# A change to a kernel

A Trainium2 kernel in raw Bass. Each change is traced through the code before it is run; then its result is given, and at the end why.

## The inputs

From the reference program:

~~~python
kernel_name = 'mk_adaln_ffn_d2_seqx_r4_f29fa9'
~~~

The reference program's inputs, by name, type and shape:

~~~text
x: float32 [8, 256, 1024]
condB_thresholds: float32 [8]
condB_deltas: float32 [8]
condB_zeropoints: float32 [8]
itok_B_0_2: int32 [8]
L0_ffn_router_w: float32 [4, 1024]
L0_ffn_A: float32 [4, 16, 1024]
L0_ffn_B: float32 [4, 1024, 16]
L1_cond_W: float32 [1024, 1024]
L1_cond_lora_A: float32 [5, 1024, 32]
L1_cond_lora_B_w: float32 [1024, 32]
L1_ffn_gate: float32 [8, 16]
L1_ffn_kernel: float32 [1024, 1024]
L1_ffn_bias: float32 [1024]
L1_ffn_lora_A: float32 [16, 32, 1024]
L1_ffn_lora_B: float32 [16, 1024, 32]
L1_ffn_lora_A_shared: float32 [32, 1024]
L1_ffn_lora_B_shared: float32 [1024, 32]
~~~

## The kernel

This version passes the check below. Parts that the changes do not touch are left out, as marked.

~~~python
import numpy as np
import concourse.bass as bass
from concourse import mybir
F32 = mybir.dt.float32
F32R = mybir.dt.float32r
I16 = mybir.dt.int16
I32 = mybir.dt.int32
U8 = mybir.dt.uint8
ALU = mybir.AluOpType
ACT = mybir.ActivationFunctionType
AX = mybir.AxisListType.X
P = 128
BATCH = 8
TOK = 256
TT = TOK // P
D = 1024
KT = D // P
G = 8
E, R0 = 4, 16
ER = E * R0
RT = ER + E
R = 32
NL = 16
RG = P // NL
NG = R // RG
LAB = 5
HALF = D // 2
HALVES = 2
STEPS = HALVES * KT
BG = P // R
# ... lines 31 to 33 left out
LORA1 = 0.5
def build(nc, a, out_t, itok):
    arena = [(nc.sbuf_base + 31) // 32 * 32]
    def place(name, shape, dt, at=None, after=0):
        size = int(np.prod(shape[1:])) * mybir.dt.size(dt)
        size = (size + 31) // 32 * 32
        if at is None:
            at = arena[0]
            arena[0] += size
        t = nc.alloc_sbuf_tensor_at(name, shape, dt, offset=at + after)
        return t[:], at
    p_hi, _ = place("p_hi", [P, HALVES, KT, HALF], F32R)
    p_lo, p_lo_at = place("p_lo", [P, HALVES, KT, HALF], F32R)
    p_hi_at = p_lo_at - HALVES * KT * HALF * 4
    half_bytes = KT * HALF * 4
    val, _ = place("val", [P, 3, KT, TOK], F32)
    absx, _ = place("absx", [P, KT, TOK], F32)
    level, _ = place("level", [P, 2, KT, TOK], I16)
    inside, _ = place("inside", [P, 2, KT, TOK], U8)
    xq, _ = place("xq", [P, 2, KT, TOK], F32)
    xbuf, xbuf_at = place("xbuf", [P, 2, KT, TOK], F32)
    x1_hi, x1_at = place("x1_hi", [P, 2, KT, TOK], F32R)
    x1_lo, x1_lo_at = place("x1_lo", [P, 2, KT, TOK], F32R)
    ub, ub_at = place("ub", [P, 2, KT, 2 * R], F32)
    tb, tb_at = place("tb", [2 * R, 2, D], F32)
    uall, _ = place("uall", [P, BATCH, KT, R], F32)
# ... lines 60 to 66 stand in the diff
    par, _ = place("par", [P, 3, G], F32)
    thr, _ = place("thr", [P, G], F32)
    inv, _ = place("inv", [P, G], F32)
    shift, _ = place("shift", [P, G], F32)
    unshift, _ = place("unshift", [P, G], F32)
    width, _ = place("width", [P, G], F32)
    before, _ = place("before", [P, TT, E, E], F32)
    lg, _ = place("lg", [P, TT, E], F32)
    beats, _ = place("beats", [P, TT, E, E], F32)
    ties, _ = place("ties", [P, TT, E, E], F32)
    rank, _ = place("rank", [P, TT, E], F32)
    best, _ = place("best", [P, TT], F32)
    gap, _ = place("gap", [P, TT, E], F32)
# ... lines 80 to 86 stand in the diff
    gmix, _ = place("gmix", [P, BATCH, RG], F32)
    la, _ = place("la", [P, NG, D], F32, p_hi_at)
    lb, _ = place("lb", [P, NG, D], F32, p_lo_at)
    kst, _ = place("kst", [P, KT, HALF], F32, p_hi_at, half_bytes)
    aefft, _ = place("aefft", [P, KT, BATCH * R], F32, p_lo_at, half_bytes)
    alt, _ = place("alt", [P, BATCH // BG, D], F32, p_lo_at, half_bytes + KT * BATCH * R * 4)
    kp_hi, _ = place("kp_hi", [P, KT, HALF], F32R, x1_at)
    kp_lo, _ = place("kp_lo", [P, KT, HALF], F32R, x1_lo_at)
    w_bytes = KT * P * 4
    w_hi = [place(f"w_hi{i}", [P, KT, P], F32R, xbuf_at, 2 * i * w_bytes)[0] for i in range(2)]
    w_lo = [place(f"w_lo{i}", [P, KT, P], F32R, xbuf_at, (2 * i + 1) * w_bytes)[0] for i in range(2)]
    wst, _ = place("wst", [P, KT, P], F32, ub_at)
# ... lines 99 to 116 stand in the diff
    ub_in = [sem("ub_in0"), sem("ub_in1")]
    tb_in = [sem("tb_in0"), sem("tb_in1")]
    t_stored, v_stored = [sem("t_stored0"), sem("t_stored1")], sem("v_stored")
# ... lines 120 to 126 stand in the diff
    kfull, k_sum, kp_hi_made, kp_lo_made = sem("kfull"), sem("k_sum"), sem("kp_hi_made"), sem("kp_lo_made")
    w_hi_made, w_lo_made = sem("w_hi_made"), sem("w_lo_made")
    ufull, u_made = sem("ufull"), sem("u_made")
    ofull, p_hi_made, ofree = sem("ofull"), sem("p_hi_made"), sem("ofree")
    abs_made, levels_made, raised = sem("abs_made"), sem("levels_made"), sem("raised")
    valued, masked, merged, q_made = sem("valued"), sem("masked"), sem("merged"), sem("q_made")
    mid_made, gate_step, gap_made, exp_made = sem("mid_made"), sem("gate_step"), sem("gap_made"), sem("exp_made")
    mg_made, mgt_full, mgt_made = sem("mg_made"), sem("mgt_full"), sem("mgt_made")
    dfull, x1_made, x1_hi_made, x1_lo_made = sem("dfull"), sem("x1_made"), sem("x1_hi_made"), sem("x1_lo_made")
# ... lines 136 to 156 stand in the diff
    k_v = a["k"].rearrange("(o p) (h c) -> h p o c", p=P, c=HALF)
# ... lines 158 to 200 stand in the diff
                sp.wait_ge(ufull, min(n, KT))
                sp.dma_start(wst, w_v[n % KT]).then_inc(w_in, 16)
                if n == 1:
                    sp.wait_ge(kp_hi_made, KT)
                    sp.wait_ge(kp_lo_made, KT)
                    sp.wait_ge(vfull, 1)
                    sp.dma_start(kst, k_v[1]).then_inc(k_in, 16)
                if n == KT + 1:
                    sp.wait_ge(v_made, HALVES)
                    for b in range(BATCH):
                        sp.dma_start(t_dram[b, R:2 * R], tst[3 * R:4 * R, 0]).then_inc(v_stored, 16)
                if n == KT + 2:
                    for s in range(2):
# ... lines 214 to 274 stand in the diff
                    act.wait_ge(ofull, n - 1)
                nc.scalar.activation(w_hi[n % 2], wst, ACT.Copy).then_inc(w_hi_made, 1)
            def kp_split(h):
                for o in range(KT):
                    act.wait_ge(k_sum, h * KT + o + 1)
                    if h == 1 and o == 0:
                        act.wait_ge(ofull, KT)
                    nc.scalar.activation(kp_hi[:, o], kst[:, o], ACT.Copy).then_inc(kp_hi_made, 1)
            def v_rows(h):
                act.wait_ge(vfull, h + 1)
                nc.scalar.activation(tst[3 * R:4 * R, 0, h * HALF:(h + 1) * HALF], misc[3 * R:4 * R], ACT.Copy,
                                     scale=LORA1).then_inc(v_made, 1)
            def gate_exp(c):
                act.wait_ge(gap_made, c + 1)
# ... lines 289 to 421 stand in the diff
                    dve.wait_ge(ofull, n - 1)
                nc.vector.tensor_tensor(w_lo[n % 2], wst, w_hi[n % 2].bitcast(F32), ALU.subtract).then_inc(w_lo_made, 1)
            def k_add(h):
                for o in range(KT):
                    dve.wait_ge(kfull, h * KT + o + 1)
                    nc.vector.tensor_tensor(kst[:, o], sbank[o % 2], kst[:, o], ALU.add).then_inc(k_sum, 1)
            def kp_lo_part(h):
                for o in range(KT):
                    dve.wait_ge(kp_hi_made, h * KT + o + 1)
                    nc.vector.tensor_tensor(kp_lo[:, o], kst[:, o], kp_hi[:, o].bitcast(F32), ALU.subtract).then_inc(kp_lo_made, 1)
            dve.wait_ge(consts_in, 16 * N_CONST)
            nc.vector.tensor_tensor(gmix, gate_rep.unsqueeze(2).to_broadcast([P, BATCH, RG]),
                                    gsel.unsqueeze(1).to_broadcast([P, BATCH, RG]), ALU.mult).then_inc(gmix_made, 1)
            nc.vector.max(thr, par[:, 0])
            nc.vector.reciprocal(inv, par[:, 1])
            nc.vector.tensor_scalar(width, par[:, 1], LEVELS, None, ALU.mult)
            nc.vector.tensor_tensor(shift, par[:, 1], par[:, 2], ALU.mult).then_inc(table_step, 1)
            dve.wait_ge(table_step, 1)
            nc.vector.tensor_scalar(unshift, shift, -1.0, None, ALU.mult).then_inc(tables, 1)
            GATE_STEPS = 10
            def gate(c):
                done = [0]
                def then(ins):
                    done[0] += 1
                    ins.then_inc(gate_step, 1)
                    dve.wait_ge(gate_step, c * GATE_STEPS + done[0])
                mid = midbank[:, 0:TT * RT].rearrange("p (t m) -> p t m", t=TT)
                dve.wait_ge(mid_made, c + 1)
                then(nc.vector.tensor_copy(lg, mid[:, :, ER:RT]))
                then(nc.vector.reduce_max(best, lg, AX))
                nc.vector.tensor_tensor(gap, lg, best.unsqueeze(2).to_broadcast([P, TT, E]), ALU.subtract).then_inc(gap_made, 1)
                mine = lg.unsqueeze(3).to_broadcast([P, TT, E, E])
                other = lg.unsqueeze(2).to_broadcast([P, TT, E, E])
                then(nc.vector.tensor_tensor(ties, other, mine, ALU.is_equal))
                then(nc.vector.tensor_tensor(ties, ties, before, ALU.mult))
                then(nc.vector.tensor_tensor(beats, other, mine, ALU.is_gt))
                then(nc.vector.tensor_tensor(beats, beats, ties, ALU.add))
                then(nc.vector.reduce_sum(rank, beats, AX))
                dve.wait_ge(exp_made, c + 1)
                then(nc.vector.scalar_tensor_tensor(gates, rank, TOP_K, expo, ALU.is_lt, ALU.mult))
                then(nc.vector.reduce_sum(total, gates, AX))
                then(nc.vector.reciprocal(total, total))
                nc.vector.scalar_tensor_tensor(gates, gates, LORA0, total.unsqueeze(2).to_broadcast([P, TT, E]),
                                               ALU.mult, ALU.mult).then_inc(gate_scaled, 1)
# ... lines 466 to 500 stand in the diff
                nc.vector.tensor_tensor(p_lo[:, h, i], obank[n % RING], p_hi[:, h, i].bitcast(F32), ALU.subtract).then_inc(ofree, 1)
                if n == KT - 1:
# ... lines 503 to 604 stand in the diff
                        mm(sbank[i % 2][:, 0:BATCH * R], wst[:, o], aefft[:, o], start=o == 0, stop=False)
                    for q in range(BATCH // BG):
                        last = mm(sbank[i % 2][:, q * P:(q + 1) * P], alt[:, q, i * P:(i + 1) * P], cbd[:, q],
                                  start=False, stop=q == BATCH // BG - 1)
                    last.then_inc(ufull, 1)
# ... lines 610 to 616 stand in the diff
                        pe.wait_ge(kp_lo_made, h * KT + o + 1)
                    mm(obank[n % RING], w_hi[n % 2][:, o], kp_hi[:, o], start=o == 0, stop=False)
                    mm(obank[n % RING], w_hi[n % 2][:, o], kp_lo[:, o], start=False, stop=False)
                    last = mm(obank[n % RING], w_lo[n % 2][:, o], kp_hi[:, o], start=False, stop=o == KT - 1)
# ... lines 621 to 645 stand in the diff
                    for k in range(KT):
                        mm(o, p_hi[:, h, k, at:at + P], x1_hi[:, s, k], start=k == 0, stop=False)
                        mm(o, p_hi[:, h, k, at:at + P], x1_lo[:, s, k], start=False, stop=False)
                        mm(o, p_lo[:, h, k, at:at + P], x1_hi[:, s, k], start=False, stop=False)
                    mm(o, ident, x1_hi[:, s, j], start=False, stop=False)
# ... lines 651 to 668 stand in the diff
    v = {k: np.asarray(x) for k, x in inputs.items()}
    c = np.ascontiguousarray
    i4, i16 = np.arange(E), np.arange(P)
    before = np.broadcast_to((i4[None, :] < i4[:, None]).astype(np.float32), (P, TT, E, E))
    arrays = {
        "xt": c(v["x"].reshape(BATCH * TOK, D).T),
        "par": c(np.broadcast_to(np.stack([v["condB_thresholds"], v["condB_deltas"], v["condB_zeropoints"]]), (P, 3, G))),
        "ra": c(np.concatenate([v["L0_ffn_A"].reshape(ER, D), v["L0_ffn_router_w"]]).reshape(RT, KT, P).transpose(2, 1, 0)),
        "ber": c(v["L0_ffn_B"].transpose(0, 2, 1).reshape(ER, D)),
# ... lines 678 to 681 left out
        "la": c(v["L1_ffn_lora_A"].transpose(1, 0, 2).reshape(NG, P, D).transpose(1, 0, 2)),
        "lb": c(v["L1_ffn_lora_B"].transpose(2, 0, 1).reshape(NG, P, D).transpose(1, 0, 2)),
        "gate_rep": c(np.tile(v["L1_ffn_gate"].T, (RG, 1))),
        "bw": c(np.tile(v["L1_cond_lora_B_w"].reshape(KT, P, R).transpose(1, 0, 2), (1, 1, BG))),
        "al": c(v["L1_cond_lora_A"].reshape(LAB, KT, P, R).transpose(0, 2, 1, 3)),
        "alt": c(v["L1_cond_lora_A"].transpose(0, 2, 1)),
        "bias": c(v["L1_ffn_bias"].reshape(KT, P).T),
        "gsel": (i16[:, None] // NL == np.arange(RG)[None, :]).astype(np.float32),
        "bdmask": (i16[:, None] // R == i16[None, :] // R).astype(np.float32),
        "ident": np.eye(P, dtype=np.float32),
        "before": c(before),
        "itok": c(v["itok_B_0_2"].reshape(1, BATCH)),
    }
    nc = bacc.Bacc("TRN2", target_bir_lowering=False, num_devices=1)
    aps = {k: nc.dram_tensor(f"{k}_in", x.shape, mybir.dt.from_np(x.dtype), kind="ExternalInput").ap() for k, x in arrays.items()}
    out_t = nc.dram_tensor("out_t", (D, BATCH * TOK), F32, kind="ExternalOutput").ap()
    itok = aps.pop("itok")
    build(nc, aps, out_t, itok)
    r = run_bass_kernel_spmd(nc, [{f"{k}_in": x for k, x in arrays.items()}], core_ids=[0])
    return c(r.results[0]["out_t"].T).reshape(BATCH, TOK, D)
~~~

## The check

Each version is built for the chip and then run in the instruction-level simulator with its race detector on. The run must end, and the outputs must be finite and agree with the reference within bounds. A version can fail by a data race, a semaphore race, a deadlock, NaN or inf, wrong values, a read of memory that it has not written, or a refusal by the build. The simulator fills memory that was never written with NaN and refuses most reads of bytes that still belong to an earlier tile.

## Change 1, to the kernel above

~~~diff
--- before.py
+++ after.py
@@ -60,7 +60,7 @@
     ra, _ = place("ra", [P, KT, RT], F32)
     ber, _ = place("ber", [ER, D], F32)
     mg, _ = place("mg", [P, TT, ER], F32)
-    mgt, mgt_at = place("mgt", [ER, TOK], F32)
+    mgt, mgt_at = place("mgt", [ER, 2, TOK], F32)
     zt, zt_at = place("zt", [2 * R, TOK], F32)
     ident, _ = place("ident", [P, P], F32R)
     bias, _ = place("bias", [P, KT], F32)
@@ -80,7 +80,6 @@
     expo, _ = place("expo", [P, TT, E], F32)
     gates, _ = place("gates", [P, TT, E], F32)
     total, _ = place("total", [P, TT], F32)
-    idle, _ = place("idle", [P, 1], F32)
     itok_sb, _ = place("itok_sb", [1, BATCH], I32)
     gate_rep, _ = place("gate_rep", [P, BATCH], F32)
     gsel, _ = place("gsel", [P, RG], F32)
@@ -99,18 +98,18 @@
     ident_raw, _ = place("ident_raw", [P, P], F32, zt_at)
     tst, _ = place("tst", [P, 2, D], F32, tb_at)
     bw, _ = place("bw", [P, KT, P], F32)
-    cbd, _ = place("cbd", [P, BATCH // BG, P], F32)
+    cbd, _ = place("cbd", [P, BATCH // BG, P], F32, mgt_at, TOK * 4)
     bdmask, _ = place("bdmask", [P, P], F32, mgt_at)
     assert arena[0] <= nc.sbuf_usable_end, (arena[0], nc.sbuf_usable_end)
     t_dram = nc.dram_tensor("t_dram", (BATCH, 2 * R, D), F32).ap()
     bank = [nc.alloc_psum_tensor(f"bank{i}", [P, HALF], F32)[:] for i in range(8)]
     obank, sbank = bank[0:4], bank[4:6]
     zbank, midbank = bank[6], bank[7]
-    misc = zbank
+    misc, cbank = zbank, midbank
     mgbank = midbank[:, HALF // 2:HALF]
     sem = nc.alloc_semaphore
-    consts_in, lora_in, lb_in, shared_in, itok_in, alt_in, ra_in = (
-        sem(n) for n in ("consts_in", "lora_in", "lb_in", "shared_in", "itok_in", "alt_in", "ra_in"))
+    consts_in, lora_in, lb_in, shared_in, bw_in, itok_in, alt_in, ra_in = (
+        sem(n) for n in ("consts_in", "lora_in", "lb_in", "shared_in", "bw_in", "itok_in", "alt_in", "ra_in"))
     xq_in = [sem("xq_in0"), sem("xq_in1")]
     k_in, w_in = sem("k_in"), sem("w_in")
     xbuf_in = [sem("xbuf_in0"), sem("xbuf_in1")]
@@ -120,7 +119,7 @@
     out_stored = [sem("out_stored0"), sem("out_stored1")]
     ident_made = sem("ident_made")
     tables, table_step, gmix_made = sem("tables"), sem("table_step"), sem("gmix_made")
-    sfull, sfree = sem("sfull"), sem("sfree")
+    afull, afree, tfull = sem("afull"), sem("afree"), sem("tfull")
     cfull, cbd_made = sem("cfull"), sem("cbd_made")
     vfull, v_made = sem("vfull"), sem("v_made")
     t_made = sem("t_made")
@@ -136,21 +135,30 @@
     gate_scaled = sem("gate_scaled")
     zfull, zt_made = sem("zfull"), sem("zt_made")
     PAIRS = KT // 2
-    RINGS = BATCH - 2
     RING = len(obank)
     N_CONST = 7
-    AHEAD = [(0, 0), (0, 1)]
-    TAKEN = [1, 2, 1, 2, 1, 1, 1, 1, 1, 0, 1, 0, 1, 1, 0, 0]
-    MID0 = 5
-    order = [(c, g) for c in range(2) for g in range(G)][len(AHEAD):]
-    GROUPS = [[order.pop(0) for _ in range(m)] for m in TAKEN]
-    assert not order
+    AHEAD = 5
+    TAKEN = [2, 1, 2, 1, 2, 1, 2, 1, 1, 1, 1, 1, 1, 1, 0, 1] + [0 if i % 5 == 4 else 1 for i in range(50)]
+    ORDER = [(c, g) for c in range(BATCH) for g in range(G)]
+    SLOTS = STEPS + BATCH * KT
+    TAKEN += [0] * (SLOTS - len(TAKEN))
+    assert AHEAD + sum(TAKEN) == len(ORDER)
+    starts = [AHEAD + sum(TAKEN[:i]) for i in range(SLOTS + 1)]
+    GROUPS = [ORDER[starts[i]:starts[i + 1]] for i in range(SLOTS)] + [[]]
+    DONE = [max(i for i in range(SLOTS) if (c, G - 1) in GROUPS[i]) for c in range(BATCH)]
+    MID = {d + 1: c for c, d in enumerate(DONE)}
+    GATE = {d + 2: c for c, d in enumerate(DONE)}
+    TURN = {d + 4: c for c, d in enumerate(DONE)}
+    OUT = {d + 5: c for c, d in enumerate(DONE)}
+    LAYER0 = [[0, 1, 4, 6]] * (BATCH - 2) + [[KT - 1] * PAIRS, []]
+    def pairs_after(b, j):
+        return [p for p, at in enumerate(LAYER0[b]) if at == j]
+    def slot(b, j):
+        return STEPS + b * KT + j
     def acc(c):
         return c % 2
     def turn(c, g):
         return acc(c) if g == 0 else 2 if g % 2 else 1 - acc(c)
-    def of_batch(t, u, ahead):
-        return 2 * t + u + ahead, (u + ahead) % 2, t + (u + ahead) // 2
     x_v = a["xt"].rearrange("(k p) t -> p k t", p=P)
     out_v = out_t.rearrange("(k p) t -> p k t", p=P)
     w_v = a["w"].rearrange("(o p) (i c) -> i p o c", p=P, c=P)
@@ -158,43 +166,41 @@
     with nc.allow_non_contiguous_dma(reason="rows of 1 KB and small constants"), nc.Block() as block:
         @block.gpsimd
         def _(pool):
-            for c in range(2):
-                pool.dma_start(xq[:, c], x_v[:, :, c * TOK:(c + 1) * TOK]).then_inc(xq_in[c], 16)
-            with pool.Fori(0, RINGS // 2) as t:
-                for u in range(2):
-                    c, s, k = of_batch(t, u, 2)
+            for c in range(BATCH):
+                if c >= 2:
                     pool.wait_ge(levels_made, (c - 1) * G)
-                    pool.dma_start(xq[:, s], x_v[:, :, bass.ds(c * TOK, TOK)]).then_inc(xq_in[s], 16)
+                    pool.wait_ge(abs_made, c - 1)
+                pool.dma_start(xq[:, c % 2], x_v[:, :, c * TOK:(c + 1) * TOK]).then_inc(xq_in[c % 2], 16)
         @block.sync
         def _(sp):
             for dst, name in ((par, "par"), (gate_rep, "gate_rep"), (gsel, "gsel"), (bdmask, "bdmask"), (ident_raw, "ident"),
                               (before, "before"), (bias, "bias")):
                 sp.dma_start(dst, a[name]).then_inc(consts_in, 16)
-            sp.dma_start(la, a["la"]).then_inc(lora_in, 16)
             sp.dma_start(tst[2 * R:3 * R, 0], a["as"]).then_inc(shared_in, 16)
             sp.dma_start(tst[2 * R:3 * R, 1], a["bst"]).then_inc(shared_in, 16)
             sp.dma_start(kst, k_v[0]).then_inc(k_in, 16)
-            sp.dma_start(bw, a["bw"]).then_inc(shared_in, 16)
+            sp.dma_start(la, a["la"]).then_inc(lora_in, 16)
             sp.dma_start(itok_sb, itok).then_inc(itok_in, 16)
+            sp.dma_start(bw, a["bw"]).then_inc(bw_in, 16)
             sp.dma_start(wst, w_v[0]).then_inc(w_in, 16)
             sp.dma_start(lb, a["lb"]).then_inc(lb_in, 16)
             sp.dma_start(ra, a["ra"]).then_inc(ra_in, 16)
             sp.dma_start(ber, a["ber"]).then_inc(ra_in, 16)
             sp.wait_ge(itok_in, 16)
+            label = [sp.value_load(itok_sb[0:1, b:b + 1], min_val=0, max_val=LAB - 1) for b in range(BATCH)]
             for b in range(BATCH):
-                row = sp.value_load(itok_sb[0:1, b:b + 1], min_val=0, max_val=LAB - 1)
                 sp.dma_start(alt[b % BG * R:(b % BG + 1) * R, b // BG],
-                             a["alt"][bass.ds(row, 1)].rearrange("o r i -> (o r) i")).then_inc(alt_in, 16)
+                             a["alt"][bass.ds(label[b], 1)].rearrange("o r i -> (o r) i")).then_inc(alt_in, 16)
             for g in range(NG):
                 sp.wait_ge(t_made, 2 * (g + 1))
                 for b in range(BATCH):
                     sp.dma_start(t_dram[b, g * RG:(g + 1) * RG], tst[b * RG:(b + 1) * RG, g % 2]).then_inc(t_stored[g % 2], 16)
-            def adapters(b, s):
-                sp.dma_start(ub[:, s, :, 0:R], uall[:, bass.ds(b, 1)].rearrange("p o k r -> p (o k) r")).then_inc(ub_in[s], 16)
-                row = sp.value_load(itok_sb[0:1, bass.ds(b, 1)], min_val=0, max_val=LAB - 1)
-                sp.dma_start(ub[:, s, :, R:2 * R], a["al"][bass.ds(row, 1)].rearrange("o p k r -> p (o k) r")).then_inc(ub_in[s], 16)
-            def rows(b, s):
-                sp.dma_start(tb[:, s], t_dram[bass.ds(b, 1)].rearrange("o r d -> (o r) d")).then_inc(tb_in[s], 16)
+            def adapters(b):
+                s = b % 2
+                sp.dma_start(ub[:, s, :, 0:R], uall[:, b]).then_inc(ub_in[s], 16)
+                sp.dma_start(ub[:, s, :, R:2 * R], a["al"][bass.ds(label[b], 1)].rearrange("o p k r -> p (o k) r")).then_inc(ub_in[s], 16)
+            def rows(b):
+                sp.dma_start(tb[:, b % 2], t_dram[b]).then_inc(tb_in[b % 2], 16)
             for n in range(1, STEPS):
                 sp.wait_ge(w_hi_made, n)
                 sp.wait_ge(w_lo_made, n)
@@ -214,61 +220,62 @@
                         sp.wait_ge(t_stored[s], 16 * BATCH * NG // 2)
                     sp.wait_ge(v_stored, 16 * BATCH)
                     for b in range(2):
-                        rows(b, b)
+                        rows(b)
             sp.wait_ge(w_hi_made, STEPS)
             sp.wait_ge(w_lo_made, STEPS)
             sp.wait_ge(u_made, KT)
             for b in range(2):
-                adapters(b, b)
+                adapters(b)
             for b in range(2):
                 sp.wait_ge(ofull, STEPS - 1 + b)
                 sp.dma_start(xbuf[:, b], x_v[:, :, b * TOK:(b + 1) * TOK]).then_inc(xbuf_in[b], 16)
-            def store(b, s):
+            for b in range(BATCH):
+                if b + 2 < BATCH:
+                    sp.wait_ge(ofull, STEPS + (b + 1) * KT)
+                    adapters(b + 2)
+                    rows(b + 2)
                 sp.wait_ge(ofree, STEPS + (b + 1) * KT)
-                sp.dma_start(out_v[:, :, bass.ds(b * TOK, TOK)], xbuf[:, s]).then_inc(out_stored[s], 16)
-            with sp.Fori(0, RINGS // 2) as t:
-                for u in range(2):
-                    b, s, k = of_batch(t, u, 0)
-                    sp.wait_ge(ofull, STEPS + (b + 1) * KT)
-                    adapters(b + 2, s)
-                    rows(b + 2, s)
-                    store(b, s)
-                    sp.wait_ge(out_stored[s], 16 * (k + 1))
-                    sp.dma_start(xbuf[:, s], x_v[:, :, bass.ds((b + 2) * TOK, TOK)]).then_inc(xbuf_in[s], 16)
-            for b in range(RINGS, BATCH):
-                store(b, b % 2)
+                sp.dma_start(out_v[:, :, b * TOK:(b + 1) * TOK], xbuf[:, b % 2]).then_inc(out_stored[b % 2], 16)
+                if b + 2 < BATCH:
+                    sp.wait_ge(out_stored[b % 2], 16 * (b // 2 + 1))
+                    sp.dma_start(xbuf[:, b % 2], x_v[:, :, (b + 2) * TOK:(b + 3) * TOK]).then_inc(xbuf_in[b % 2], 16)
             for s in range(2):
                 sp.wait_ge(out_stored[s], 16 * BATCH // 2)
         @block.scalar
         def _(act):
-            def magnitude(c, s, k):
-                act.wait_ge(xq_in[s], 16 * (k + 1))
-                if not (isinstance(c, int) and c == 0):
+            def magnitude(c):
+                if c:
                     act.wait_ge(q_made, c)
-                nc.scalar.activation(absx, xq[:, s], ACT.Abs).then_inc(abs_made, 1)
-            def levels(c, s, g):
-                if g >= 2:
+                nc.scalar.activation(absx, xq[:, c % 2], ACT.Abs).then_inc(abs_made, 1)
+            def levels(c, g):
+                if g == 0:
+                    act.wait_ge(xq_in[c % 2], 16 * (c // 2 + 1))
+                if c * G + g >= 2:
                     act.wait_ge(raised, c * G + g - 1)
-                elif not (isinstance(c, int) and c == 0):
-                    act.wait_ge(raised, c * G + g - 1)
-                nc.scalar.activation(level[:, g % 2], xq[:, s], ACT.Copy, scale=inv[:, g:g + 1]).then_inc(levels_made, 1)
-            def raise_levels(c, s, g):
+                nc.scalar.activation(level[:, g % 2], xq[:, c % 2], ACT.Copy, scale=inv[:, g:g + 1]).then_inc(levels_made, 1)
+            def raise_levels(c, g):
                 act.wait_ge(levels_made, c * G + g + 1)
-                first = isinstance(c, int) and c == 0
-                if g == 2 and not first:
+                if c and g == 2:
                     act.wait_ge(mid_made, c)
                 elif g >= 3:
                     act.wait_ge(merged, c * (G - 1) + g - 2)
-                elif g == 1 and not first:
+                elif c and g == 1:
                     act.wait_ge(merged, c * (G - 1))
-                elif g == 0 and not first:
+                elif c and g == 0:
                     act.wait_ge(merged, c * (G - 1) - 1)
-                nc.scalar.activation(val[:, turn(s, g)], level[:, g % 2], ACT.Relu, bias=shift[:, g:g + 1],
+                nc.scalar.activation(val[:, turn(c, g)], level[:, g % 2], ACT.Relu, bias=shift[:, g:g + 1],
                                      scale=par[:, 1, g:g + 1]).then_inc(raised, 1)
-            def quant(c, s, k, g):
+            def quant(c, g):
+                if c == 0 and g == 0:
+                    levels(0, 0)
+                    magnitude(0)
                 if g + 1 < G:
-                    levels(c, s, g + 1)
-                raise_levels(c, s, g)
+                    levels(c, g + 1)
+                elif c + 1 < BATCH:
+                    levels(c + 1, 0)
+                raise_levels(c, g)
+                if c and g == 0:
+                    magnitude(c)
             def weight_hi(n):
                 act.wait_ge(w_in, 16 * (n + 1))
                 if n >= 2:
@@ -289,133 +296,116 @@
                 nc.scalar.activation(expo, gap, ACT.Exp).then_inc(exp_made, 1)
             def gated_out(c):
                 act.wait_ge(mgt_full, c + 1)
-                if not (isinstance(c, int) and c == 0):
-                    act.wait_ge(dfull, c * PAIRS)
-                nc.scalar.activation(mgt, mgbank[0:ER, 0:TOK], ACT.Copy).then_inc(mgt_made, 1)
-            def prologue_quant(c, g):
-                if g == 0:
-                    act.wait_ge(xq_in[c], 16)
-                    levels(c, c, 0)
-                quant(c, c, 0, g)
-                if g == 0 and c:
-                    magnitude(c, c, 0)
+                if c >= 2:
+                    act.wait_ge(dfull, (c - 1) * PAIRS)
+                nc.scalar.activation(mgt[:, c % 2], mgbank[0:ER, 0:TOK], ACT.Copy).then_inc(mgt_made, 1)
+            def gated_steps(k):
+                if k in OUT:
+                    gated_out(OUT[k])
+                if k in GATE:
+                    gate_exp(GATE[k])
+            def x1_part(c, p):
+                act.wait_ge(x1_made, c * PAIRS + p + 1)
+                if c >= 2:
+                    act.wait_ge(ofull, STEPS + (c - 1) * KT)
+                pair = slice(2 * p, 2 * p + 2)
+                nc.scalar.activation(x1_hi[:, c % 2, pair], xbuf[:, c % 2, pair], ACT.Copy).then_inc(x1_hi_made, 1)
+            def rows_out(n):
+                g, h = divmod(n, HALVES)
+                act.wait_ge(tfull, n + 1)
+                if g >= 2 and h == 0:
+                    act.wait_ge(t_stored[g % 2], 16 * BATCH * (g // 2))
+                nc.scalar.activation(tst[0:2 * R, g % 2, h * HALF:(h + 1) * HALF], obank[n % RING][0:2 * R],
+                                     ACT.Copy).then_inc(t_made, 1)
             act.wait_ge(tables, 1)
             nc.scalar.activation(ident, ident_raw, ACT.Copy).then_inc(ident_made, 1)
-            magnitude(0, 0, 0)
-            for o in range(KT):
-                act.wait_ge(sfull, o + 1)
-                nc.scalar.activation(aefft[:, o].rearrange("p (b g r) -> p b g r", b=BATCH, g=NG),
-                                     sbank[o % 2][:, 0:BATCH * R].rearrange("p (g b r) -> p b g r", g=NG, b=BATCH),
-                                     ACT.Copy).then_inc(sfree, 1)
-                if o == KT // 2:
-                    prologue_quant(*AHEAD[0])
-            prologue_quant(*AHEAD[1])
+            quant(*ORDER[0])
             kp_split(0)
             weight_hi(0)
+            quant(*ORDER[1])
+            for m in range(KT // 2):
+                act.wait_ge(afull, m + 1)
+                for i in range(2):
+                    last = nc.scalar.activation(
+                        aefft[:, 2 * m + i].rearrange("p (b g r) -> p b g r", b=BATCH, g=NG),
+                        obank[m][:, i * BATCH * R:(i + 1) * BATCH * R].rearrange("p (g b r) -> p b g r", g=NG, b=BATCH), ACT.Copy)
+                last.then_inc(afree, 1)
+            quant(*ORDER[2])
             for n in range(NG * HALVES):
-                g, h = divmod(n, HALVES)
-                act.wait_ge(sfull, KT + n + 1)
-                if g >= 2 and h == 0:
-                    act.wait_ge(t_stored[g % 2], 16 * BATCH * (g // 2))
-                nc.scalar.activation(tst[0:2 * R, g % 2, h * HALF:(h + 1) * HALF], sbank[n % 2][0:2 * R],
-                                     ACT.Copy).then_inc(t_made, 1)
+                rows_out(n)
+                if n == NG:
+                    quant(*ORDER[3])
+            quant(*ORDER[4])
             v_rows(0)
             for c, g in GROUPS[0]:
-                prologue_quant(c, g)
+                quant(c, g)
             for n in range(STEPS):
                 h, i = divmod(n, KT)
-                for c, g in GROUPS[n + 1] if n + 1 < STEPS else []:
-                    prologue_quant(c, g)
+                for c, g in GROUPS[n + 1]:
+                    quant(c, g)
                 if h == 0:
                     act.wait_ge(ufull, i + 1)
                     nc.scalar.activation(uall[:, :, i], sbank[i % 2][:, 0:BATCH * R].rearrange("p (b r) -> p b r", b=BATCH),
                                          ACT.Copy).then_inc(u_made, 1)
                 if n + 1 < STEPS:
                     weight_hi(n + 1)
-                if n == KT + 1:
-                    gate_exp(0)
-                if n == KT + 3:
-                    gated_out(0)
+                gated_steps(n)
                 act.wait_ge(ofull, n + 1)
                 nc.scalar.activation(p_hi[:, h, i], obank[n % RING], ACT.Copy).then_inc(p_hi_made, 1)
                 if n == KT - 1:
                     kp_split(1)
                     v_rows(1)
-            def x1_part(c, s, p):
-                act.wait_ge(x1_made, c * PAIRS + p + 1)
-                if not (isinstance(c, int) and c < 2):
-                    act.wait_ge(ofull, STEPS + (c - 1) * KT)
-                nc.scalar.activation(x1_hi[:, s, 2 * p:2 * p + 2], xbuf[:, s, 2 * p:2 * p + 2], ACT.Copy).then_inc(x1_hi_made, 1)
-            TAKES = [[], [0], [1, 2], [3], [4, 5], [6], [7], []]
-            def batch(t, u, quants, follows):
-                b, s, _ = of_batch(t, u, 0)
-                n, ns, _ = of_batch(t, u, 1)
-                c, cs, ck = of_batch(t, u, 2)
-                if quants:
-                    act.wait_ge(xq_in[cs], 16 * (ck + 1))
-                    levels(c, cs, 0)
-                    quant(c, cs, ck, 0)
+            for p in range(PAIRS):
+                x1_part(0, p)
+            TAKES = [[], [0], [1], [2], [3], [4], [5], [6, 7]]
+            for b in range(BATCH):
                 for j in range(KT):
                     if j == 0:
                         act.wait_ge(zfull, b + 1)
-                        if not (isinstance(b, int) and b == 0):
+                        if b:
                             act.wait_ge(ofull, STEPS + b * KT)
                         nc.scalar.activation(zt, zbank[0:2 * R, 0:TOK], ACT.Copy).then_inc(zt_made, 1)
-                        if quants:
-                            magnitude(c, cs, ck)
-                        if follows:
-                            gate_exp(n)
-                    if quants and j + 1 < G:
-                        quant(c, cs, ck, j + 1)
-                    if follows:
-                        if j == 2:
-                            gated_out(n)
-                        if 3 <= j < 3 + PAIRS:
-                            x1_part(n, ns, j - 3)
+                    for c, g in GROUPS[slot(b, j) + 1]:
+                        quant(c, g)
                     for m in TAKES[j]:
                         act.wait_ge(ofull, STEPS + b * KT + m + 1)
-                        nc.scalar.activation(xbuf[:, s, m], obank[m % RING][:, 0:TOK], ACT.Identity,
+                        nc.scalar.activation(xbuf[:, b % 2, m], obank[m % RING][:, 0:TOK], ACT.Identity,
                                              bias=bias[:, m:m + 1]).then_inc(ofree, 1)
-            for p in range(PAIRS):
-                x1_part(0, 0, p)
-            with act.Fori(0, RINGS // 2) as t:
-                for u in range(2):
-                    batch(t, u, True, True)
-            batch(RINGS // 2, 0, False, True)
-            batch(RINGS // 2, 1, False, False)
+                    gated_steps(slot(b, j))
+                    for p in pairs_after(b, j - 1) + (pairs_after(b, j) if j == KT - 1 else []):
+                        x1_part(b + 1, p)
         @block.vector
         def _(dve):
-            def value(c, s, g):
+            def value(c, g):
                 dve.wait_ge(raised, c * G + g + 1)
-                v = val[:, turn(s, g)]
+                v = val[:, turn(c, g)]
                 nc.vector.tensor_scalar(v, v, width[:, g:g + 1], unshift[:, g:g + 1], ALU.min, ALU.add).then_inc(valued, 1)
             def mask(c, g):
                 if g == 1:
                     dve.wait_ge(abs_made, c + 1)
+                    if c:
+                        dve.wait_ge(merged, c * (G - 1))
+                elif g >= 3:
+                    dve.wait_ge(merged, c * (G - 1) + g - 2)
                 nc.vector.tensor_scalar(inside[:, g % 2], absx, thr[:, g - 1:g], None, ALU.is_le).then_inc(masked, 1)
-            def before_merge(c, g):
+            def merge(c, g):
                 dve.wait_ge(valued, c * G + g + 1)
                 dve.wait_ge(masked, c * (G - 1) + g)
                 if g >= 2:
                     dve.wait_ge(merged, c * (G - 1) + g - 1)
-            def merge(s, g):
-                nc.vector.copy_predicated(val[:, acc(s)], inside[:, g % 2], val[:, turn(s, g)]).then_inc(merged, 1)
-            def finish(c, s):
+                nc.vector.copy_predicated(val[:, acc(c)], inside[:, g % 2], val[:, turn(c, g)]).then_inc(merged, 1)
+            def finish(c):
                 dve.wait_ge(merged, (c + 1) * (G - 1))
-                nc.vector.scalar_tensor_tensor(val[:, acc(s)], absx, thr[:, G - 1:G], val[:, acc(s)],
+                nc.vector.scalar_tensor_tensor(val[:, acc(c)], absx, thr[:, G - 1:G], val[:, acc(c)],
                                                ALU.is_gt, ALU.mult).then_inc(q_made, 1)
-            def quant(c, s, g):
-                value(c, s, g)
-                if g:
-                    before_merge(c, g)
+            def quant(c, g):
+                value(c, g)
                 if g + 1 < G:
                     mask(c, g + 1)
-                else:
-                    nc.vector.memset(idle, 0.0)
                 if g:
-                    merge(s, g)
+                    merge(c, g)
                 if g + 1 == G:
-                    finish(c, s)
+                    finish(c)
             def weight_lo(n):
                 dve.wait_ge(w_hi_made, n + 1)
                 if n >= 2:
@@ -466,35 +456,39 @@
                 dve.wait_ge(gate_scaled, c + 1)
                 nc.vector.tensor_tensor(mg.rearrange("p t (e r) -> p t e r", e=E), mid[:, :, 0:ER].rearrange("p t (e r) -> p t e r", e=E),
                                         gates.unsqueeze(3).to_broadcast([P, TT, E, R0]), ALU.mult).then_inc(mg_made, 1)
-            def x1_sum(c, s, k, p):
+            def x1_sum(c, p):
                 dve.wait_ge(dfull, c * PAIRS + p + 1)
                 if p == 0:
-                    dve.wait_ge(xbuf_in[s], 16 * (k + 1))
-                pair = xbuf[:, s, 2 * p:2 * p + 2].rearrange("p k t -> p (k t)")
+                    dve.wait_ge(xbuf_in[c % 2], 16 * (c // 2 + 1))
+                pair = xbuf[:, c % 2, 2 * p:2 * p + 2].rearrange("p k t -> p (k t)")
                 nc.vector.tensor_tensor(pair, sbank[p % 2], pair, ALU.add).then_inc(x1_made, 1)
-            def x1_part(c, s, p):
+            def x1_part(c, p):
                 dve.wait_ge(x1_hi_made, c * PAIRS + p + 1)
-                nc.vector.tensor_tensor(x1_lo[:, s, 2 * p:2 * p + 2], xbuf[:, s, 2 * p:2 * p + 2],
-                                        x1_hi[:, s, 2 * p:2 * p + 2].bitcast(F32), ALU.subtract).then_inc(x1_lo_made, 1)
-            for c, g in AHEAD:
-                quant(c, c, g)
+                pair = slice(2 * p, 2 * p + 2)
+                nc.vector.tensor_tensor(x1_lo[:, c % 2, pair], xbuf[:, c % 2, pair], x1_hi[:, c % 2, pair].bitcast(F32),
+                                        ALU.subtract).then_inc(x1_lo_made, 1)
+            quant(*ORDER[0])
             dve.wait_ge(k_in, 16)
             k_add(0)
             kp_lo_part(0)
             weight_lo(0)
+            quant(*ORDER[1])
+            quant(*ORDER[2])
             dve.wait_ge(cfull, 1)
             for q in range(BATCH // BG):
-                last = nc.vector.scalar_tensor_tensor(cbd[:, q], misc[:, q * P:(q + 1) * P], LORA1, bdmask, ALU.mult, ALU.mult)
+                last = nc.vector.scalar_tensor_tensor(cbd[:, q], cbank[:, q * P:(q + 1) * P], LORA1, bdmask, ALU.mult, ALU.mult)
             last.then_inc(cbd_made, 1)
+            quant(*ORDER[3])
+            quant(*ORDER[4])
             for n in range(STEPS):
                 h, i = divmod(n, KT)
                 if n == KT - 1:
                     dve.wait_ge(k_in, 32)
                     k_add(1)
                 for c, g in GROUPS[n]:
-                    quant(c, c, g)
-                if n == KT + 1:
-                    gate(0)
+                    quant(c, g)
+                if n in GATE:
+                    gate(GATE[n])
                 if n + 1 < STEPS and n + 1 != KT:
                     weight_lo(n + 1)
                 dve.wait_ge(p_hi_made, n + 1)
@@ -503,102 +497,104 @@
                     weight_lo(KT)
                     kp_lo_part(1)
             for p in range(PAIRS):
-                x1_sum(0, 0, 0, p)
-                x1_part(0, 0, p)
-            def batch(t, u, quants, follows):
-                n, ns, nk = of_batch(t, u, 1)
-                c, cs, _ = of_batch(t, u, 2)
+                x1_sum(0, p)
+                x1_part(0, p)
+            for b in range(BATCH):
                 for j in range(KT):
-                    if follows:
-                        if 3 <= j < 3 + PAIRS:
-                            x1_sum(n, ns, nk, j - 3)
-                        if 4 <= j < 4 + PAIRS:
-                            x1_part(n, ns, j - 4)
-                    if quants:
-                        quant(c, cs, j)
-                    if follows and j == 0:
-                        gate(n)
-            with dve.Fori(0, RINGS // 2) as t:
-                for u in range(2):
-                    batch(t, u, True, True)
-            batch(RINGS // 2, 0, False, True)
+                    for p in pairs_after(b, j - 1):
+                        x1_sum(b + 1, p)
+                    for p in pairs_after(b, j - 2):
+                        x1_part(b + 1, p)
+                    for c, g in GROUPS[slot(b, j)]:
+                        quant(c, g)
+                    if slot(b, j) in GATE:
+                        gate(GATE[slot(b, j)])
+                for p in pairs_after(b, KT - 2):
+                    x1_part(b + 1, p)
+                for p in pairs_after(b, KT - 1):
+                    x1_sum(b + 1, p)
+                    x1_part(b + 1, p)
         @block.tensor
         def _(pe):
             mm = nc.tensor.matmul
             gm = gmix.rearrange("p b r -> p (b r)")
             pe.wait_ge(gmix_made, 1)
-            pe.wait_ge(lora_in, 16)
-            for o in range(KT):
-                if o >= 2:
-                    pe.wait_ge(sfree, o - 1)
-                for g in range(NG):
-                    last = mm(sbank[o % 2][:, g * BATCH * RG:(g + 1) * BATCH * RG], la[:, g, o * P:(o + 1) * P], gm, start=True, stop=True)
-                last.then_inc(sfull, 1)
             def k_update(h):
                 for o in range(KT):
                     if o >= 2:
                         pe.wait_ge(k_sum, h * KT + o - 1)
-                    elif h == 0:
-                        pe.wait_ge(sfree, KT - 1 + o)
-                    else:
+                    elif h:
                         pe.wait_ge(u_made, KT - 1 + o)
                     mm(sbank[o % 2], tst[2 * R:3 * R, 0, o * P:(o + 1) * P], tst[2 * R:3 * R, 1, h * HALF:(h + 1) * HALF],
                        start=True, stop=True).then_inc(kfull, 1)
             def v_product(h):
                 pe.wait_ge(k_sum, (h + 1) * KT)
                 if h == 0:
-                    pe.wait_ge(cbd_made, 1)
+                    pe.wait_ge(bw_in, 16)
                 else:
                     pe.wait_ge(v_made, 1)
                 for o in range(KT):
                     last = mm(misc, bw[:, o], kst[:, o], start=o == 0, stop=o == KT - 1)
                 last.then_inc(vfull, 1)
-            pe.wait_ge(shared_in, 48)
+            pe.wait_ge(shared_in, 32)
+            pe.wait_ge(k_in, 16)
             k_update(0)
-            pe.wait_ge(sfree, KT)
+            pe.wait_ge(lora_in, 16)
             for o in range(KT):
-                last = mm(misc[:, 0:BATCH * R], bw[:, o], aefft[:, o], start=o == 0, stop=o == KT - 1)
+                at = o % 2 * BATCH * R
+                for g in range(NG):
+                    last = mm(obank[o // 2][:, at + g * BATCH * RG:at + (g + 1) * BATCH * RG], la[:, g, o * P:(o + 1) * P], gm,
+                              start=True, stop=True)
+                if o % 2:
+                    last.then_inc(afull, 1)
+            v_product(0)
+            pe.wait_ge(bw_in, 16)
+            pe.wait_ge(afree, KT // 2)
+            for o in range(KT):
+                last = mm(cbank[:, 0:BATCH * R], bw[:, o], aefft[:, o], start=o == 0, stop=o == KT - 1)
             last.then_inc(cfull, 1)
             pe.wait_ge(lb_in, 16)
             for n in range(NG * HALVES):
                 g, h = divmod(n, HALVES)
-                if n < 2:
-                    pe.wait_ge(k_sum, KT - 1 + n)
-                else:
-                    pe.wait_ge(t_made, n - 1)
-                mm(sbank[n % 2][0:2 * R], gm, lb[:, g, h * HALF:(h + 1) * HALF], start=True, stop=True).then_inc(sfull, 1)
-            v_product(0)
+                if n >= RING:
+                    pe.wait_ge(t_made, n - RING + 1)
+                mm(obank[n % RING][0:2 * R], gm, lb[:, g, h * HALF:(h + 1) * HALF], start=True, stop=True).then_inc(tfull, 1)
             pe.wait_ge(ra_in, 32)
-            def mid(c, s):
+            def mid(c):
                 pe.wait_ge(q_made, c + 1)
-                if not (isinstance(c, int) and c == 0):
+                if c:
                     pe.wait_ge(mg_made, c)
                 for t in range(TT):
                     for k in range(KT):
-                        last = mm(midbank[:, t * RT:(t + 1) * RT], val[:, acc(s), k, t * P:(t + 1) * P], ra[:, k],
+                        last = mm(midbank[:, t * RT:(t + 1) * RT], val[:, acc(c), k, t * P:(t + 1) * P], ra[:, k],
                                   start=k == 0, stop=k == KT - 1)
                 last.then_inc(mid_made, 1)
             def gated_turn(c):
                 pe.wait_ge(mg_made, c + 1)
-                if not (isinstance(c, int) and c == 0):
+                if c:
                     pe.wait_ge(mgt_made, c)
+                else:
+                    pe.wait_ge(ident_made, 1)
                 for t in range(TT):
                     last = mm(mgbank[0:ER, t * P:(t + 1) * P], mg[:, t], ident.bitcast(F32), start=True, stop=True)
                 last.then_inc(mgt_full, 1)
             def layer0(c, p):
                 pe.wait_ge(mgt_made, c + 1)
-                if not (isinstance(c, int) and c == 0 and p < 2):
+                if c * PAIRS + p >= 2:
                     pe.wait_ge(x1_made, c * PAIRS + p - 1)
                 for k in (2 * p, 2 * p + 1):
-                    last = mm(sbank[p % 2][:, k % 2 * TOK:(k % 2 + 1) * TOK], ber[:, k * P:(k + 1) * P], mgt, start=True, stop=True)
+                    last = mm(sbank[p % 2][:, k % 2 * TOK:(k % 2 + 1) * TOK], ber[:, k * P:(k + 1) * P], mgt[:, c % 2], start=True, stop=True)
                 last.then_inc(dfull, 1)
             pe.wait_ge(alt_in, 16 * BATCH)
+            pe.wait_ge(cbd_made, 1)
             for n in range(STEPS):
                 h, i = divmod(n, KT)
+                if n in MID:
+                    mid(MID[n])
                 if h == 0:
                     pe.wait_ge(w_in, 16 * (n + 1))
                     if i < 2:
-                        pe.wait_ge(t_made, NG * HALVES - 1 + i)
+                        pe.wait_ge(k_sum, KT - 1 + i)
                     else:
                         pe.wait_ge(u_made, i - 1)
                     for o in range(KT):
@@ -610,7 +606,9 @@
                 if n == KT - 1:
                     k_update(1)
                 pe.wait_ge(w_lo_made, n + 1)
-                if n >= RING:
+                if n < RING:
+                    pe.wait_ge(t_made, NG * HALVES - RING + 1 + n)
+                else:
                     pe.wait_ge(ofree, n - RING + 1)
                 for o in range(KT):
                     if i == 0:
@@ -621,25 +619,21 @@
                 last.then_inc(ofull, 1)
                 if n == KT - 1:
                     v_product(1)
-                if n == MID0:
-                    mid(0, 0)
-                if n == KT + 2:
-                    pe.wait_ge(ident_made, 1)
-                    gated_turn(0)
+                if n in TURN:
+                    gated_turn(TURN[n])
             for p in range(PAIRS):
                 layer0(0, p)
-            def batch(t, u, follows):
-                b, s, sk = of_batch(t, u, 0)
-                n, ns, _ = of_batch(t, u, 1)
+            for b in range(BATCH):
+                s = b % 2
                 pe.wait_ge(x1_made, (b + 1) * PAIRS)
-                pe.wait_ge(ub_in[s], 32 * (sk + 1))
+                pe.wait_ge(ub_in[s], 32 * (b // 2 + 1))
                 for k in range(KT):
                     last = mm(zbank[0:2 * R, 0:TOK], ub[:, s, k], xbuf[:, s, k], start=k == 0, stop=k == KT - 1)
                 last.then_inc(zfull, 1)
-                if follows:
-                    mid(n, ns)
                 pe.wait_ge(x1_lo_made, (b + 1) * PAIRS)
                 for j in range(KT):
+                    if slot(b, j) in MID:
+                        mid(MID[slot(b, j)])
                     h, at = j // (KT // 2), j % (KT // 2) * P
                     pe.wait_ge(ofree, STEPS + b * KT + j - RING + 1)
                     o = obank[j % RING][:, 0:TOK]
@@ -651,18 +645,12 @@
                     mm(o, ident, x1_lo[:, s, j], start=False, stop=False)
                     if j == 0:
                         pe.wait_ge(zt_made, b + 1)
-                        pe.wait_ge(tb_in[s], 16 * (sk + 1))
+                        pe.wait_ge(tb_in[s], 16 * (b // 2 + 1))
                     mm(o, tb[:, s, j * P:(j + 1) * P], zt, start=False, stop=True).then_inc(ofull, 1)
-                    if follows:
-                        if j == 1:
-                            gated_turn(n)
-                        if 2 <= j < 2 + PAIRS:
-                            layer0(n, j - 2)
-            with pe.Fori(0, RINGS // 2) as t:
-                for u in range(2):
-                    batch(t, u, True)
-            batch(RINGS // 2, 0, True)
-            batch(RINGS // 2, 1, False)
+                    if slot(b, j) in TURN:
+                        gated_turn(TURN[slot(b, j)])
+                    for p in pairs_after(b, j):
+                        layer0(b + 1, p)
 def kernel(**inputs):
     import concourse.bacc as bacc
     from concourse.bass_utils import run_bass_kernel_spmd
~~~

### Trace

1. The hunks, in order.
- `mgt` becomes `[ER, 2, TOK]`. `idle` goes. `cbd` moves onto `mgt_at + TOK*4`.
- `cbank = midbank` is new. The semaphores `bw_in`, `afull`, `afree` and `tfull` are new, and `sfull`/`sfree` go.
- The dynamic loops give way to static slots: `AHEAD`, `TAKEN`, `GROUPS`, `DONE`, `MID`, `GATE`, `TURN`, `OUT`, `LAYER0`.
- Pool loads of `xq` are unrolled. SP reorders its loads, keeps eight `label` values and unrolls the stores.
- ACT: `quant` prefetches the next levels, `aefft` is read from `obank`, and `rows_out` reads `obank`. `gated_steps` is new, and the batch loop goes by slots.
- DVE: `mask` gains `merged` waits, and the `memset` of `idle` goes. `quant`, `gate`, `x1_sum` and `x1_part` go by slots.
- PE: the order of products before the steps changes. `mid`, `gated_turn` and `layer0` go by slots.

2. Space. `mgt` grows from 1024 to 2048 bytes, `cbd` gives back 2·128·4 = 1024, and `idle` gives back 32. The total falls.

3. Does `cbd` clash with its host? `bdmask` takes bytes 0 to 511 of the place and `cbd` takes 1024 to 2047, which is `mgt[:, 1]`. The first write to that half is `gated_out(1)`, which waits `mgt_full >= 2`. The PE raises that after step 10, while `cbd` is last read at step 7 (`h == 0`). MATMULs complete in program order by the Trainium skill's TensorE page. `bdmask` is read before `cbd_made`, for which PE waits ahead of step 0. This closes.

4. Banks before the steps. `aefft` products go to `obank[o // 2]`, and ACT copies them and raises `afree`. PE waits `afree >= 4` before `cbank` and the `lb` products, so `obank[0..3]` are free. Later `lb` products wait `t_made >= n - 3`. Step n < 4 waits `t_made >= 5 + n`, which covers the last reader of bank n. `sbank` for i < 2 waits `k_sum >= 7 + i`. `cbank` is read by DVE before `cbd_made`, and `mid(0)` comes later on PE. All close.

5. Slot arithmetic. The first sixteen entries of `TAKEN` sum to 12 + 6 + 0 + 1 = 19, and the fifty others to 40. 5 + 19 + 40 = 64, so the assert holds. `starts`: slot 0 takes orders 5 and 6; slot 1 takes 7; slots 2 to 6 take 8-9, 10, 11-12, 13, 14-15. Slots 7 to 13 take 16 to 22, slot 14 none, slot 15 takes 23. From slot 16, order 24 + k sits at slot 16 + 5·(k // 4) + k % 4.
- The last order of c is 8c + 7, so `DONE` = 1, 6, 15, 24, 34, 44, 54, 64.
- `MID` = 2, 7, 16, 25, 35, 45, 55, 65.
- `TURN` = 5, 10, 19, 28, 38, 48, 58, 68.
- `OUT` = 6, 11, 20, 29, 39, 49, 59, 69.

6. Quantiser, first trips. `raise_levels(1, 2)` is order 10, which ACT runs at n = 2 and which waits `mid_made >= 1`. PE runs `mid(0)` at the start of n = 2 and needs `q_made >= 1`, from order 7, which DVE runs at n = 1. No cycle. Order 8 runs `magnitude(1)` after `q_made >= 1`, so `absx` is free. `xq` reloads wait both `levels_made` and `abs_made`. These close.

7. Bank 7 around step 7. `mid(1)` waits `q_made >= 2` and `mg_made >= 1`, not `mgt_made`. `gated_out(0)` reads `mgbank`, in the same bank, on ACT at n = 6. Does anything order them? PE's step 6 wants only `w_lo_made`, `u_made >= 5` and `ofree >= 3`, none of which follows `gated_out(0)`. ACT reaches that read after `magnitude(2)`, which itself waits `q_made >= 2`. So PE's write and ACT's read of one bank are released by the same event and left unordered. The columns are disjoint (0 to 135 against 256 to 511). The skill's PSUM page counts even disjoint columns of a bank and quadrant as a collision if simultaneous. ACT first performs an Abs over 2048 columns, a copy and a weight copy, so an overlap in time is possible, not certain. In the old order `layer0` of batch c - 1 waited `mgt_made` before `mid(c)`.

8. `layer0` in the batches, with `slot(b, j) = 16 + 8b + j`. `LAYER0` gives `[0, 1, 4, 6]` for b = 0 to 5, `[7, 7, 7, 7]` for b = 6 and nothing for b = 7. The first call `layer0(b + 1, 0)` sits at slot 16 + 8b, and it waits `mgt_made >= b + 2`. That needs `gated_turn(b + 1)` earlier on PE.
- b = 0: slot 16, `TURN[1]` slot 10. Fine.
- b = 1, 2, 3: slots 24, 32, 40 against turns at 19, 28, 38. Fine.
- b = 4: slot 48 against turn at 48. The body issues `gated_turn(TURN[slot(b, j)])` before the `layer0` loop. ACT reaches `gated_out(5)` in slot 49; its slot-48 order 51 needs `merged >= 43`, from order 49, which DVE does in slot 47. Slot 50 holds no order, and slot 49's ofull wait is met by PE's j = 0. Fine.
- b = 5: slot 56 against turn at slot 58. PE would need `mgt_made >= 7` two slots before it issues `gated_turn(6)`.

9. Following b = 5. The only increment of `mgt_made` is in `gated_out(c)`, once for each c, so it stands at 6 after c = 5. The seventh is `gated_out(6)`, called on ACT at slot 59 and gated by `act.wait_ge(mgt_full, c + 1)`, that is 7. The seventh `mgt_full` comes from `gated_turn(6)` on PE at slot 58, j = 2 of b = 5. PE is stopped at slot 56, j = 0, in `layer0(6, 0)` at `pe.wait_ge(mgt_made, 7)`. The TensorE queue cannot pass its own wait to reach a later MATMUL.

10. Is `DONE[6] = 54` sound? Order 55 has k = 31: 16 + 5·7 + 3 = 54. In the range of 50, i = 38 gives 38 % 5 = 3, so the slot holds one order. `pairs_after(5, 0)` returns `[0]`. Confirmed.

11. The remaining places. b = 6 calls `layer0(7, p)` at slot 71, after `TURN` 68 and `OUT` 69. `mgt[:, c % 2]` is rewritten after `dfull >= (c - 1)·4`, which covers the reads of c - 2. `adapters(b + 2)` and `rows(b + 2)` wait for all of batch b's `ofull`. These close.

12. Weighing. The circular wait of steps 8 and 9 holds on every schedule: PE waits in batch 5 for a copy that needs a later PE instruction. The unordered bank use of step 7 comes earlier in the run, but it touches disjoint columns and is a collision only if the two accesses coincide. The forecast is that the simulation stops in batch 5 with PE waiting on `mgt_made`.

Verdict before the run: it deadlocks (chance of passing: 3 in 100).

### Result

The version failed with a data race.

~~~text
PsumBankConflict: PSUM bank conflict (core 0): Activation READ(bank7) and the earlier PE WRITE(bank7) both use PSUM bank 7, partitions 0-31, and nothing orders them: the earlier instruction is PE instruction #329 and engine Activation is only synchronized with PE instructions through #296.
Prior Instruction I-2585 :  PE Matmult out=[dt.float32@bank7_set+68:[[512, 128], [1, 68]]] in=[dt.float32@ra_62_set:[[544, 128], [1, 68]], dt.float32@val_51_set+2176:[[6144, 128], [1, 128]]] start_tensor_calc=True stop_tensor_calc=False tile_size=(128, 128) tile_position=(0, 0) 
Current Instruction I-633 : ACT Activation wait:S[mgt_full]>=1 out=[dt.float32@mgt_65_set:[[512, 64], [1, 256]]] in=[dt.float32@bank7_set+256:[[512, 64], [1, 256]], 0, 1, 0] func=ActivationFunctionType.Copy  update:S[mgt_made]++1
~~~

## Trying a fix

Step 7 found it. PE #329 is `mid(1)` (`val` offset 2176 = 2048 + 128), and the current instruction is `gated_out(0)` reading columns 256 to 511. `mid(c)` must wait `mgt_made >= c`. The second edit removes the `layer0(6, 0)` deadlock of steps 8 and 9.

~~~diff
--- before.py
+++ after.py
@@ -151,5 +151,5 @@
     TURN = {d + 4: c for c, d in enumerate(DONE)}
     OUT = {d + 5: c for c, d in enumerate(DONE)}
-    LAYER0 = [[0, 1, 4, 6]] * (BATCH - 2) + [[KT - 1] * PAIRS, []]
+    LAYER0 = [[0, 1, 4, 6]] * (BATCH - 3) + [[3, 4, 5, 6], [KT - 1] * PAIRS, []]
     def pairs_after(b, j):
         return [p for p, at in enumerate(LAYER0[b]) if at == j]
@@ -564,5 +564,5 @@
                 pe.wait_ge(q_made, c + 1)
                 if c:
-                    pe.wait_ge(mg_made, c)
+                    pe.wait_ge(mgt_made, c)
                 for t in range(TT):
                     for k in range(KT):
~~~

Each `OUT[c - 1]` slot precedes `MID[c]`, tightest 6 against 7, so the new wait can be met; `gated_turn(c - 1)` already waited `mg_made >= c`. `layer0(6, 0)` moves to slot 59, where ACT reaches `gated_out(6)` needing only PE's j = 2 result and no quantiser order from slot 60. `LAYER0` keeps eight entries. The remaining risk is another fault later in the batches, hidden by the early stop. Chance of passing: 88 in 100.

The patched version passed the check.

The run confirms a version with both edits, in the simulator and not on a chip. The patch cures the race; it gives up the overlap of `mid(c)` with `gated_out(c - 1)` and the early slots of `layer0(6, p)`. The `mid` edit was never run without the `LAYER0` edit, so the need for the second rests on the code and not on a run. "needing only PE's j = 2 result" is false: `gated_out(6)` also waits `mgt_full` >= 7 and `dfull` >= 20. The `mgt_made` wait in `gated_turn` is now redundant.

## Why change 1 failed

The rule that decides is the check's own: two engines that use one PSUM bank in the same group of 32 partitions need an order between them, even at disjoint columns. The Trainium skill's PSUM page agrees. Before the change, PE ran `layer0` of batch c - 1, with its `mgt_made` wait, ahead of `mid(c)`. The change puts `mid(1)` at step 7, ahead of every `layer0` call, and leaves it no wait on `mgt_made`.

A chip is exposed too: if the accesses coincide in time, the PSUM page gives `PSUM_COLLISION` and mostly wrong reads. Whether they coincide was not run.

The trace in hindsight. Step 7 found the exact pair, and step 12 then misranked it: it "is a collision only if the two accesses coincide". That tests the chip's timing. The check runs with a race detector on, so step 7's own finding, "left unordered", was already a certain failure, and it lies long before slot 56.

The printed code bears step 7 out: between `ufull` of step 6 and `mid(1)` PE waits for nothing that follows `gated_out(0)`. Step 7's list of what step 6 "wants only" leaves out `w_in >= 112`. SP issues that load after `w_hi_made >= 6`, `w_lo_made >= 6` and `ufull >= 6`, so it does not follow `gated_out(0)` either.

The cycle of steps 8 to 10 holds on recounting: `layer0(6, 0)` sits at slot 56 and `TURN[6]` is 58. The run stopped earlier, so that deadlock was not run. The patched version does not have it: `layer0(6, 0)` moves to slot 59, behind `gated_turn(6)` on PE, and ACT reaches `gated_out(6)` in slot 59 without a result of PE's slot 59. The recounted slot numbers of step 5 stand.

To carry over. When a change moves an access to a PSUM bank that another engine also uses in the same group of 32 partitions, look for a chain of waits that orders the two, even at disjoint columns, and rank a missing one as a certain failure of a checker that tests ordering. Rank faults by program position as well: a conflict at step 7 is met before a deadlock in batch 5.
